# Causal latent attention with rotary positions and a two-expert routed MLP

A Trainium2 kernel in raw Bass, and a series of changes to it. Each change is traced through the code, then its result is given.

Eight batches of 512 tokens go through normalisation, rotary projection, causal attention in four groups of four heads, and a routed expert layer. Each engine walks its own list `ORDER[engine]`, made from the places, costs and prerequisites in agenda. The Tensor engine writes jobs into a ring of six PSUM banks: `take` waits until the slot's earlier job is drained, and `slot_full` with `JOB_AT` tells the Vector or Scalar engine that a job is complete. Projected q and k are split into a rounded part and a remainder, written by DMA to `q_image` and `k_image`, and read back as 32-row strips, one per head, with mask rows and two rows for the negated maximum. Counting semaphores such as `lo_ready`, `q_written`, `strips_in` and `pv_done` order the buffers between engines and DMAs.

## The inputs

The reference program's inputs, by name, type and shape:

~~~text
L0_attn_x: float32 [8, 512, 128]
L0_attn_wq: float32 [128, 128]
L0_attn_w_down: float32 [128, 64]
L0_attn_wk_up: float32 [64, 128]
L0_attn_wv_up: float32 [64, 128]
L0_attn_wo: float32 [128, 128]
L0_ffn_rw1: float32 [128, 128]
L0_ffn_rb1: float32 [128]
L0_ffn_rw2: float32 [128, 8]
L0_ffn_rb2: float32 [8]
L0_ffn_ew1: float32 [8, 128, 256]
L0_ffn_eb1: float32 [8, 256]
L0_ffn_ew2: float32 [8, 256, 128]
L0_ffn_eb2: float32 [8, 128]
~~~

## The kernel

This version passes the check below. Parts that the changes do not touch are left out, as marked.

~~~python
from contextlib import ExitStack
import numpy as np
import concourse.bass as bass
from concourse import mybir
F32 = mybir.dt.float32
F32R = mybir.dt.float32r
I32 = mybir.dt.int32
ALU = mybir.AluOpType
ACT = mybir.ActivationFunctionType
AX = mybir.AxisListType.X
P = 128
B, T, E = 8, 512, 128
H, D = 16, 8
L = E // 2
PAGE = 32
NE, HID = 8, 256
TT = T // P
NG = 4
GH = H // NG
HALVES = HID // P
NL1 = NE * HALVES
NSTEP = NG * 3
NEXP = NSTEP * 2
MAXIMA = tuple((tiles, first) for tiles in ((0, 1), (2,), (3,)) for first in (0, 2))
NM = len(MAXIMA)
NMAX = NG * NM
SCALE = float(np.float32(1.0) / np.sqrt(np.float32(D)))
BIG = float(2.0 ** 100)
EPS = 1e-5
MASK0, MAX0 = 96, 96 + 3 * TT
MAX_SLOT = 8
STRIP = P // GH
DATA, MASKED, WIDE = 3 * D, STRIP - 2, T + 2 * P
NTOP = 11
NBANK = 6
BT = B * TT
ROWS = 256
NTILE = (2 * B * T + NE * (ROWS - 1)) // ROWS
MAX_FILL = B * T // ROWS
BURST = 4
W_RING = 2 * BURST
NBURST = -(-NTILE // BURST)
WPACK = HID + HALVES * E + E + HALVES
B2, B1 = HID + HALVES * E, HID + HALVES * E + E
ZERO = 4 * TT * E
CHUNK = 3
NCHUNK = -(-2 * BT // CHUNK)
EARLY = 6
NPACK, NZERO, NCONST = 6, 5, 11
ROUTED = (0, 1, 4, B)
BANKS = {"x_cols": 1, "proj": 2, "values": 1, "router": 1, "logits": 1, "max": 2, "scores": 2, "neg_max": 2, "out_rows": 2,
         "out_cols": 1, "project": 1, "ranks": 2, "slots_in": 2, "layer1": 2, "layer2": 2}
ENGINES = ("pe", "act", "dve", "sp", "pool")
AT = dict(proj=(-0.59, -0.39, 0.57, 1.45, 1.65, 2.45), router=(0.15, 0.12), read=-2.2, max=-1.71, max_step=0.1, neg=-1.38, pv=0.64,
          stats=-1.88, route=2.42, scatter=4, burst=(11.23, 1.28), load=0.94, gather=23)
LOOK, DRIFT = 16, 0.09
HELD = {"act": 3, "dve": 2}
O_COPY = "act"
SPLIT = ("dve",) * B
def tiles_of(burst):
    return range(BURST * burst, min(NTILE, BURST * burst + BURST))
def chunk_of(c):
    return range(CHUNK * c, min(2 * BT, CHUNK * c + CHUNK))
def last_chunk(b):
    return (2 * TT * b + 2 * TT - 1) // CHUNK
def group_of(b):
    return max(k for k, lo in enumerate(ROUTED) if lo <= b)
def pv_at(n):
    return ("pe", ("pv", *divmod(min(n, NSTEP * B - 1), NSTEP)))
def agenda():
    todo = []
    def add(place, engine, step, cost, *after):
        todo.append((place, len(todo), engine, step, cost, after))
    def job(place, step, cost, drain, drain_cost, *after, drain_after=()):
        add(place, "pe", step, cost, *after)
        add(place, drain, step, drain_cost, (("pe", step), 0.2), *drain_after)
    def chunk(kind, place, first, c, *after):
        add(place, "pool", (kind, c, 0), 1.27 * len(chunk_of(c)), (pv_at(first + c), 0.2), *after)
    add(-2, "pe", ("prep", 0, 0), 7.2)
# ... lines 80 to 82 left out
    add(-1.87, "dve", ("consts", 0, 0), 0.9, (("dve", ("split", 0, 1)), 0))
    for k, lo in enumerate(ROUTED[1:-1]):
        cols = TT * (ROUTED[k + 2] - lo)
        add(AT["stats"] + 0.01 * k, "dve", ("stats", lo, 0), 0.2 * cols + 1.3, (("dve", ("split", 0, 1)), 0))
        add(AT["stats"] + 0.01 * k, "pool", ("stats", lo, 0), 0.17 * cols + 0.5, (("dve", ("stats", lo, 0)), 0.1))
    for k in range(NZERO):
        add(0.1 + 0.2 * k, "act", ("zero", k, 0), 0.7)
    for k in range(NPACK):
        add((-1.89, -1.88)[k] if k < HALVES else 0.8 * k - 0.4, "act", ("pack", k, 0), (6.0, 4.0)[k] if k < HALVES else 1.3)
    for b in range(B):
        w0, before = NG * b, NSTEP * b - 1
        routing = -1.9 if b == 0 else AT["router"][0] + AT["router"][1] * b
        xn = ("act", ("norm", b, 0)) if b else ("dve", ("norm", 0, 0))
        if b:
            add(routing - 0.01, "act", ("norm", b, 0), 1.55, (("pool", ("stats", ROUTED[group_of(b)], 0)), 0.1))
        job(routing, ("x_cols", b, 0), 0.5, "act", 0.62, (xn, 0.1),
            *([(("pe", ("router", b - 1, 0)), 0)] if b >= 2 else []))
        r_at = routing + 0.01 if b else min(-0.95, AT["router"][0])
        job(r_at, ("router", b, 0), 0.95, "act", 0.7, (("act", ("x_cols", b, 0)), 0.1),
            *([(("pe", ("logits", b - 2, 0)), 0)] if b >= 2 else []))
        job(r_at + 0.01, ("logits", b, 0), 0.9, "dve", 0.2, (("act", ("router", b, 0)), 0.1))
        first = [w0 - NG + p for p in AT["proj"]] if b else (0, -1.89, -1.89, -1.88, -1.88, -1.86)
        if b:
            job(first[0], ("x_cols", b, 1), 0.5, "act", 0.62, (xn, 0.1),
                *([(("pe", ("values", b - 2, 0)), 0)] if b >= 2 else []))
        x_t = ("act", ("x_cols", b, 1 if b else 0))
        for which in range(2):
            job(first[1 + which], ("proj", b, which), 1.9, "dve", 1.24, (x_t, 0.1), (("dve", ("prep", 0, 0)), 0.1),
                *([(("pe", ("proj", b, 0)), 0)] if which else []),
                drain_after=[((SPLIT[b - 1], ("split", b - 1, which)), 0.1)] if b else [(("dve", ("prep", 0, 0)), 0)])
        for which in range(2):
            engine = SPLIT[b]
            add(first[3 + which], engine, ("split", b, which), 2.8 if engine == "pool" else 1.85, (("dve", ("proj", b, which)), 0.1),
                *([((engine, ("split", b, 0)), 0)] if which else []),
                *([(("sp", ("write", b - 1, which)), 2.5)] if b else []))
            add(first[3 + which], "sp", ("write", b, which), (3.9, 1.95)[which], ((engine, ("split", b, which)), 0.1),
                *([(("sp", ("read", b - 1, NG - 1)), 2.5)] if b else []))
        job(w0 - 0.2, ("values", b, 0), 0.95, "dve", 0.7, (x_t, 0.1), *([(pv_at(before), 0.2)] if b else []))
        for g in range(NG):
            at = w0 + g
            add(first[5] + (AT["read"] + g if b else 0.01 * g), "sp", ("read", b, g), 1.3,
                *[(("sp", ("write", b, which)), 2.5) for which in range(2)],
                *([(pv_at(NSTEP * (b - 2) + 3 * g + 2), 0.2)] if b >= 2 else []))
            for m, (tiles, _) in enumerate(MAXIMA):
                job(at + AT["max"] + AT["max_step"] * m, ("max", b, NM * g + m), 0.34,
                    "dve", sum(2 * (i + 1) * P / 960 + 0.1 for i in tiles) + 0.07, (("sp", ("read", b, g)), 2.5))
            add(at + AT["neg"], "dve", ("negate", b, g), 0.37, (("dve", ("max", b, NM * g + NM - 1)), 0.05), (("dve", ("consts", 0, 0)), 0),
                *([(("dve", ("neg_max", *divmod(w0 + g - 2, NG))), 0)] if w0 + g >= 2 else []))
            job(at + AT["neg"] + 0.01, ("neg_max", b, g), 0.7, "dve", 0.87, (("dve", ("negate", b, g)), 0.1))
            for j in range(3):
                n = 3 * g + j
                for half in range(2):
                    job(at + j / 3 + 0.08 * half, ("scores", b, 2 * n + half), 0.32 if j == 1 else 0.36, "act",
                        0.82 if j else 1.03, (("dve", ("neg_max", b, g)), 0.1),
                        *([(("act", ("exp_table", 0, 0)), 0)] if b == n == 0 else []),
                        drain_after=[(pv_at(NSTEP * b + n - 2), 0.2)] if NSTEP * b + n >= 2 else ())
                add(at + j / 3 + AT["pv"], "pe", ("pv", b, n), (0.95, 0.75, 0.9)[j], (("act", ("scores", b, 2 * n + 1)), 0.1),
                    *([(("dve", ("values", b, 0)), 0.1)] if n == 0 else []),
                    *([((O_COPY, ("o_copy", *divmod(w0 + g - 2, NG))), 0.1)] if j == 0 and w0 + g >= 2 else []))
            add(at + 2 / 3 + AT["pv"] + 0.02, O_COPY, ("o_copy", b, g), 0.6, (("pe", ("pv", b, 3 * g + 2)), 0.2),
                *([(("dve", ("out_rows", b - 1, 1)), 0)] if b else []))
        for half in range(2):
            job(w0 + NG + 0.4 + 0.02 * half, ("out_rows", b, half), 0.95, "dve", 0.8, ((O_COPY, ("o_copy", b, NG - 1)), 0.1))
        job(w0 + NG + 0.8, ("out_cols", b, 0), 0.5, "act", 0.62, (("dve", ("out_rows", b, 1)), 0.1))
        job(w0 + NG + 1.1, ("project", b, 0), 0.95, "act", 0.62, (("act", ("out_cols", b, 0)), 0.1))
        add(w0 + NG + 1.15, "sp", ("s_out", b, 0), 0.65, (("act", ("project", b, 0)), 0.1))
    add(-0.3, "act", ("exp_table", 0, 0), 1.3, *[(("act", ("router", b, 0)), 0) for b in range(B)])
# ... lines 150 to 244 left out
ORDER, PLACE, FREED, DONE = program()
JOB_AT = {s: j for j, s in enumerate(s for s in ORDER["pe"] if s[0] in BANKS)}
def counts():
    count = {}
    for steps in ORDER.values():
        seen = {}
        for s in steps:
            seen[s[0]] = seen.get(s[0], 0) + 1
            assert count.setdefault(s, seen[s[0]]) == seen[s[0]] or s[0] not in BANKS, s
    return count
COUNT = counts()
def build(nc, x, wq, w_down, wk_up, wv_up, wo, rw1, rb1, rw2, rb2, ew1, eb1, ew2, eb2,
          cos_t, sin_t, ident_c, key_rows, query_rows, head_mask, rank_c, out):
    ctx = ExitStack()
    with ctx:
        def sb(name, shape, dt=F32):
            return ctx.enter_context(nc.sbuf_tensor(name, shape, dt))
        def sem(name):
            return ctx.enter_context(nc.semaphore(name))
        def dram(name, shape):
            return nc.dram_tensor(name, shape, F32).ap()
# ... lines 266 to 338 left out
        ring = ctx.enter_context(nc.psum_tensor("ring", [P, NBANK, T], F32))
        wide = [ctx.enter_context(nc.psum_tensor(f"wide{i}", [P, T], F32)) for i in range(2)]
# ... lines 341 to 367 left out
        done_of = {"x_cols": x_col_ready, "proj": rope_ready, "values": v_ready, "router": r_ready, "logits": logits_read,
                   "max": max_done, "scores": exp_done, "neg_max": neg_rows_ready, "out_rows": rows_ready,
                   "out_cols": o_t_ready, "project": s_ready, "ranks": ranks_read, "slots_in": slots_ready,
                   "layer1": hidden_ready, "layer2": y_ready}
        def take(pe, step):
            prev = FREED[step]
            if prev:
                pe.wait_ge(done_of[prev[0]], COUNT[prev])
            return ring[:, PLACE[step], :]
        def wait_full(eng, step):
            eng.wait_ge(slot_full, JOB_AT[step] + 1)
            return ring[:, PLACE[step], :]
        def x_of(b, n):
            return x_route if b and n == 0 else x_col[:, b % 2, :]
        def walk(engine, do):
            for kind, b, n in ORDER[engine]:
                do[kind](b, n)
        def halves_of(burst, q):
            return [k % BURST for k in tiles_of(burst) if k % BURST // 2 == q]
        block = ctx.enter_context(nc.Block())
        @block.sync
        def _(sp):
            tokens = x.rearrange("b (t p) e -> p b t e", p=P)
            tiles = x_all.rearrange("p (b t) e -> p b t e", b=B)
            sp.dma_start(tiles[:, 0], tokens[:, 0]).then_inc(s_x0, 16)
            sp.dma_start(ident[:], ident_c).then_inc(s_att_w, 16)
            sp.dma_start(w_in[:, 0, :], wq).then_inc(s_att_w, 16)
            sp.dma_start(w_in[:, 1, 0:L], w_down).then_inc(s_kv_w, 16)
# ... lines 396 to 401 left out
            for t in range(TT):
                sp.dma_start(tiles[:, 1:B, t, :], tokens[:, 1:B, t]).then_inc(s_x, 16)
            sp.dma_start(rank[:], rank_c.partition_broadcast(P)).then_inc(s_rw, 16)
            sp.dma_start(rb2_bc[:], rb2.partition_broadcast(P)).then_inc(s_rw, 16)
            sp.dma_start(w_in[:, 2, :], rw1).then_inc(s_rw, 16)
            sp.dma_start(w_in[:, 3, :], wo).then_inc(s_rw, 16)
            sp.dma_start(rw2_sb[:], rw2).then_inc(s_rw, 16)
            sp.dma_start(rb1_col[:], rb1.unsqueeze(1), allow_slow_non_contiguous=True).then_inc(s_rw, 16)
            two, ones_at, zeros_at = 2 * P, slice(3 * TT, 3 * TT + 2), slice(3 * TT + MAX_SLOT, 3 * TT + MAX_SLOT + 2)
            def constant(image, rows, cols, from_rows, which, first):
                n = cols.stop - cols.start
                source = rounded[from_rows, which, first:first + n].bitcast(F32)
                sp.dma_start(image[:, rows, cols].rearrange("h x t -> x h t"),
                             source.unsqueeze(1).to_broadcast([source.shape[0], H, n])).then_inc(image_ready, 16)
# ... lines 416 to 424 left out
            constant(q_image, slice(MASKED, STRIP), slice(T, WIDE), zeros_at, 0, 0)
            def write(b, which):
                sp.wait_ge(hi_ready, 2 * b + which + 1)
                if b >= 1:
# ... lines 429 to 431 left out
                for slot, rows in ((0, hi), (1, hi), (2, lo)) if which else ((0, hi), (2, hi), (1, lo)):
                    if rows is lo:
                        sp.wait_ge(lo_ready, 2 * b + which + 1)
                    at = slice(D * slot, D * slot + D)
                    if which:
                        sp.dma_start(k_image[:, at, :], rows).then_inc(k_written, 16)
                    else:
                        sp.dma_start(q_image[:, at, 0:T], rows).then_inc(q_written, 16)
                        sp.dma_start(q_image[:, at, T:WIDE], rows[:, 2 * P:T]).then_inc(q_written, 16)
            def read(b, g):
                if b == g == 0:
                    sp.wait_ge(image_ready, 16 * NCONST)
                if b >= 2:
                    sp.wait_ge(pv_done, NSTEP * (b - 2) + 3 * g + 3)
                sp.wait_ge(q_written, 96 * b + 96)
                sp.dma_start(q_strip[:, b % 2, g, :].bitcast(F32),
                             q_image[GH * g:GH * g + GH].rearrange("h x t -> (h x) t")).then_inc(strips_in[b % 2][g], 16)
                sp.wait_ge(k_written, 48 * b + 48)
                sp.dma_start(k_strip[:, b % 2, g, :].bitcast(F32),
                             k_image[GH * g:GH * g + GH].rearrange("h x t -> (h x) t")).then_inc(strips_in[b % 2][g], 16)
# ... lines 452 to 463 left out
            def store_rows(burst, _):
                sp.wait_ge(y_ready, 2 * burst + 2)
                for k in tiles_of(burst):
                    sp.dma_start(y_rows[ROWS * k:ROWS * k + ROWS, :].rearrange("(a p) d -> p a d", p=P),
                                 y_out[:, k % BURST, :, :]).then_inc(y_stored, 16)
            def s_out(b, _):
                sp.wait_ge(s_ready, b + 1)
                sp.dma_start(s_rows[b], s_sb[:].rearrange("p t e -> p (t e)")).then_inc(s_stored, 16)
            def fetch(b, _):
                if b == 0:
                    sp.wait_ge(y_ready, 2 * NBURST)
                    sp.wait_ge(q_written, 96 * B)
                    sp.wait_ge(k_written, 48 * B)
                sp.wait_ge(s_stored, 16 * b + 16)
                sp.dma_start(s_all[:, TT * b:TT * b + TT, :].rearrange("p t e -> p (t e)"), s_rows[b]).then_inc(fetched[b], 16)
                half = rope_t[:].rearrange("p a c t -> p (a c) t") if b < NG else last_x
                sp.dma_start(half[:, b % NG, :].rearrange("p (t e) -> p t e", e=E), tokens[:, b]).then_inc(x_again[b], 16)
            def result(b, _):
                sp.wait_ge(result_ready, b + 1)
                sp.dma_start(out[b].rearrange("(t p) e -> p t e", p=P), s_all[:, TT * b:TT * b + TT, :]).then_inc(stored, 16)
# ... lines 484 to 487 left out
        def _(pe):
            mm, turned = nc.tensor.matmul, nc.tensor.transpose
            def prep(b, n):
                pe.wait_ge(s_att_w, 32)
                pe.wait_ge(s_kv_w, 48)
                turned(wide[0][0:L, 0:E], w_in[:, 1, 0:L], ident[:]).then_inc(prep_pe, 1)
                pe.wait_ge(prep_act, 1)
                mm(wide[0][:, 0:2 * E], wd_t, kv_up, start=True, stop=True).then_inc(prep_pe, 1)
            def x_cols(b, n):
                pe.wait_ge(xn_ready, b + 1)
                ps = take(pe, ("x_cols", b, n))
                for t in range(TT):
                    last = turned(ps[:, 0, t * P:(t + 1) * P], xn[:, TT * b + t, :], ident[:])
                last.then_inc(slot_full, 1)
            def proj(b, which):
                pe.wait_ge(x_col_ready, COUNT[("x_cols", b, 1 if b else 0)])
                if b == 0:
                    pe.wait_ge(prep_dve, 2)
                ps = take(pe, ("proj", b, which))
                for term in range(2):
                    last = mm(ps[:, term, :], w_att[:, 2 * which + term, :], x_col[:, b % 2, :], start=True, stop=True)
                last.then_inc(slot_full, 1)
            def values(b, n):
                pe.wait_ge(x_col_ready, COUNT[("x_cols", b, 1 if b else 0)])
                ps = take(pe, ("values", b, n))
                for t in range(TT):
                    last = mm(ps[:, 0, t * E:(t + 1) * E], x_col[:, b % 2, t * P:(t + 1) * P], w_v[:], start=True, stop=True)
                last.then_inc(slot_full, 1)
            def router(b, n):
                pe.wait_ge(x_col_ready, COUNT[("x_cols", b, 0)])
                if b == 0:
                    pe.wait_ge(s_rw, 16 * 6)
                ps = take(pe, ("router", b, n))
                mm(ps[:, 0, :], w_in[:, 2, :], x_of(b, n), start=True, stop=True).then_inc(slot_full, 1)
            def logits(b, n):
                pe.wait_ge(r_ready, b + 1)
                ps = take(pe, ("logits", b, n))
                for t in range(TT):
                    last = mm(ps[:, 0, t * NE:(t + 1) * NE], r_act[:, b % 2, t * P:(t + 1) * P], rw2_sb[:], start=True, stop=True)
                last.then_inc(slot_full, 1)
            def ranks(b, n):
                pe.wait_ge(counted, 1)
                ps = take(pe, ("ranks", b, n))
                mm(ps[:, 0, 0:BT * NE], ones[:], lg[:, 2].rearrange("p t e -> p (t e)"), start=True, stop=False)
                mm(ps[:, 0, 0:BT * NE], before[:], lg[:, 9].rearrange("p t e -> p (t e)"), start=False, stop=True)
                mm(ps[:, 1, 0:NE], ones[:], lg[:, 2, BT - 1, :], start=True, stop=True).then_inc(slot_full, 1)
            def max_scores(b, m):
                g, (tiles, first) = m // NM, MAXIMA[m % NM]
                if m % NM == 0:
                    pe.wait_ge(strips_in[b % 2][g], 32 * (b // 2) + 32)
                ps = take(pe, ("max", b, m))
                for part in range(2):
                    i, keys = tiles[part % len(tiles)], slice(0, 2 * P) if tiles[0] == 0 or part == 0 else slice(2 * P, T)
                    queries = i * P if keys.start == 0 else T + (i - 2) * P
                    for r in range(2):
                        rows = slice(STRIP * (first + r), STRIP * (first + r) + MASKED)
                        last = mm(ps[:, r, 2 * P * part:2 * P * part + 2 * P], q_strip[rows, b % 2, g, queries:queries + P],
                                  k_strip[rows, b % 2, g, keys], start=True, stop=True)
                last.then_inc(slot_full, 1)
            def neg_max_t(b, g):
                pe.wait_ge(neg_ready, NG * b + g + 1)
                ps = take(pe, ("neg_max", b, g)).rearrange("p a t -> p (a t)")
                for k, i in enumerate((0, 1, 2, 3, 2, 3)):
                    last = turned(ps[:, k * P:(k + 1) * P], neg_max[:, g % 2, i, :], ident[:])
                last.then_inc(slot_full, 1)
            def scores(b, e):
                n, half = divmod(e, 2)
                g, j = divmod(n, 3)
                if j == 0 and half == 0:
                    pe.wait_ge(neg_rows_ready, NG * b + g + 1)
                ps = take(pe, ("scores", b, e))
                keys = (j,) if j < 2 else (3, 2)
                for k, tile in enumerate(keys):
                    for r in range(2):
                        rows = slice(STRIP * (2 * half + r), STRIP * (2 * half + r) + STRIP)
                        to, queries = (slice(j * P, T), slice(j * P, T)) if j < 2 else (slice(2 * P * k, 2 * P * k + 2 * P), slice(T, WIDE))
                        last = mm(ps[:, r, to], k_strip[rows, b % 2, g, tile * P:(tile + 1) * P],
                                  q_strip[rows, b % 2, g, queries], start=True, stop=True)
                last.then_inc(slot_full, 1)
            def pv(b, n):
                g, j = divmod(n, 3)
                if n == 0:
                    pe.wait_ge(v_ready, b + 1)
                    if b == 0:
                        pe.wait_ge(prep_dve, 3)
                if j == 0 and NG * b + g >= 2:
                    pe.wait_ge(o_done, NG * b + g - 1)
                pe.wait_ge(exp_done, NEXP * b + 2 * n + 2)
                parts = ((j, j * P, j * P),) if j < 2 else ((2, 2 * P, 2 * P), (3, P, 3 * P))
                for tile, src, dst in parts:
                    for r in range(GH):
                        last = mm(wide[g % 2][32 * r:32 * r + 32, dst:T], v_cols[:, tile, GH * g + r, :],
                                  probs[:, n % 2, r, src:src + T - dst], start=(tile == 0), stop=(tile == TT - 1),
                                  skip_group_check=True)
                last.then_inc(pv_done, 1)
            def out_rows(b, half):
                if half == 0:
                    pe.wait_ge(o_done, NG * b + NG)
                ps = take(pe, ("out_rows", b, half))
                for k in range(2):
                    for g in range(NG):
                        i = 2 * half + k
                        last = turned(ps[:, k, g * P:(g + 1) * P], o_cols[:, g, i * P:(i + 1) * P], ident[:])
                last.then_inc(slot_full, 1)
            def out_cols(b, n):
                pe.wait_ge(rows_ready, 2 * b + 2)
                ps = take(pe, ("out_cols", b, n))
                for t in range(TT):
                    last = turned(ps[:, 0, t * P:(t + 1) * P], o_rows[:, t, :], ident[:])
                last.then_inc(slot_full, 1)
            def project(b, n):
                pe.wait_ge(o_t_ready, b + 1)
                ps = take(pe, ("project", b, n))
                for t in range(TT):
                    last = mm(ps[:, 0, t * E:(t + 1) * E], o_t[:, t * P:(t + 1) * P], w_in[:, 3, :], start=True, stop=True)
                last.then_inc(slot_full, 1)
            def slots_in(burst, n):
                for k in tiles_of(burst):
                    pe.wait_ge(w_in_ring[k % W_RING], 32 * (k // W_RING) + 32)
                ps = take(pe, ("slots_in", burst, n))
                for k in tiles_of(burst):
                    for a in range(2):
                        at = ROWS * (k % BURST) + P * a
                        last = turned(ps[:, at // T, at % T:at % T + P], slots[:, k % W_RING, a, :], ident[:])
                last.then_inc(slot_full, 1)
# ... lines 613 to 635 left out
        def _(act):
            copy, activation = nc.scalar.copy, nc.scalar.activation
            loads = [0]
            def load_table(func):
                if loads[0]:
                    act.wait_ge(act_step, loads[0])
                loads[0] += 1
                activation(table_out[:], table_in[:], func).then_inc(act_step, 1)
            def silu_table(b, n):
                load_table(ACT.Silu)
            def exp_table(b, n):
                load_table(ACT.Exp)
            def prep(b, n):
                act.wait_ge(prep_pe, 1)
                copy(wd_t, wide[0][0:L, 0:E]).then_inc(prep_act, 1)
                act.wait_ge(prep_dve, 1)
                load_table(ACT.Silu)
            def pack(k, n):
                if k < HALVES:
                    act.dma_start(w_pack[:, :, B1 + k:B1 + k + 1], eb1[:, k * P:(k + 1) * P].unsqueeze(2),
                                  allow_slow_non_contiguous=True).then_inc(s_pack, 16)
                elif k < 2 * HALVES:
                    f = k - HALVES
# ... lines 659 to 664 left out
            def zero(k, n):
                if k == 0:
                    act.wait_ge(prep_pool, 3)
                per = NTILE * ROWS // P * E
                blank, flat = pair_in[:].rearrange("p a c n -> p (a c n)"), slot_rows.rearrange("(p r) d -> p (r d)", p=P)
                n = min(ZERO, per - ZERO * k)
                act.dma_start(flat[:, ZERO * k:ZERO * k + n], blank[:, 0:n]).then_inc(zeroed, 16)
            def norm(b, n):
                act.wait_ge(shift_ready, group_of(b))
                for t in range(TT * b, TT * b + TT):
                    last = activation(xn[:, t, :], x_all[:, t, :], ACT.Identity, scale=rstd[:, t:t + 1],
                                      bias=shift[:, t:t + 1])
                last.then_inc(xn_ready, 1)
            def x_cols(b, n):
                ps = wait_full(act, ("x_cols", b, n))
                copy(x_of(b, n), ps[:, 0, :]).then_inc(x_col_ready, 1)
            def router(b, n):
                if b == 0:
                    act.wait_ge(s_rw, 16 * 6)
                ps = wait_full(act, ("router", b, n))
                activation(r_act[:, b % 2, :], ps[:, 0, :], ACT.Silu, bias=rb1_col[:]).then_inc(r_ready, 1)
            def gap(b, n):
                act.wait_ge(gap_ready, 1)
                activation(top[:, 5, :], top[:, 4, :], ACT.Tanh, scale=0.5).then_inc(tanh_ready, 1)
            def o_copy(b, g):
                if b >= 1:
                    act.wait_ge(rows_ready, 2 * b)
                act.wait_ge(pv_done, NSTEP * b + 3 * g + 3)
                copy(o_cols[:, g, :], wide[g % 2][:]).then_inc(o_done, 1)
            def scores(b, e):
                n, half = divmod(e, 2)
                lo = (0, P, P)[n % 3]
                if NSTEP * b + n >= 2:
                    act.wait_ge(pv_done, NSTEP * b + n - 1)
                ps = wait_full(act, ("scores", b, e))
                activation(probs[:, n % 2, 2 * half:2 * half + 2, lo:T], ps[:, :, lo:T], ACT.Exp,
                           scale=SCALE).then_inc(exp_done, 1)
            def out_cols(b, n):
                ps = wait_full(act, ("out_cols", b, n))
                copy(o_t[:], ps[:, 0, :]).then_inc(o_t_ready, 1)
            def project(b, n):
                ps = wait_full(act, ("project", b, n))
                if b >= 1:
                    act.wait_ge(s_stored, 16 * b)
                copy(s_sb[:].rearrange("p t e -> p (t e)"), ps[:, 0, :]).then_inc(s_ready, 1)
            def slots_in(burst, n):
                ps = wait_full(act, ("slots_in", burst, n))
                width = ROWS * len(tiles_of(burst))
                copy(slots_t[:, 0:width], ps[:].rearrange("p a t -> p (a t)")[:, 0:width]).then_inc(slots_ready, 1)
            def layer1(burst, q):
                ps = wait_full(act, ("layer1", burst, q))
                for c in halves_of(burst, q):
                    for f in range(HALVES):
                        last = activation(hidden[:, c, f, :], ps[:, c % 2, f * ROWS:(f + 1) * ROWS], ACT.Silu,
                                          bias=w_ring[:, BURST * (burst % 2) + c, B1 + f:B1 + f + 1])
                last.then_inc(hidden_ready, 1)
            def gate(b, n):
                act.wait_ge(mixed, b + 1)
                activation(xn[:, TT * b:TT * b + TT, :], xn[:, TT * b:TT * b + TT, :], ACT.Silu).then_inc(gated, 1)
# ... lines 724 to 728 left out
        def _(dve):
            V = nc.vector
            tt, ts, stt, reduce = V.tensor_tensor, V.tensor_scalar, V.scalar_tensor_tensor, V.tensor_reduce
            steps = [0]
            def link(ins):
                ins.then_inc(dve_step, 1)
                steps[0] += 1
                dve.wait_ge(dve_step, steps[0])
            V.memset(half_exp[:], -0.5)
            V.memset(table_in[:], 0.0)
            V.memset(ones[:], 1.0).then_inc(prep_dve, 1)
            def prep(b, n):
                dve.wait_ge(s_att_w, 32)
                V.tensor_copy(w_att[:, 0, :], w_in[:, 0, :])
# ... lines 743 to 750 left out
                ins.then_inc(prep_dve, 1)
            def consts(b, n):
                dve.wait_ge(prep_pool, 3)
                V.memset(v_cols[:, :, :, D:D + 1], 1.0).then_inc(prep_dve, 1)
            def row_stats(first, n):
                lo, hi = (TT * b for b in ROUTED[group_of(first):group_of(first) + 2])
                if first:
# ... lines 758 to 768 left out
                ts(mean[:, cut], mv[:, 0, cut], 0.5, None, ALU.mult)
                if first:
                    ts(mean_neg[:, cut], mv[:, 0, cut], -0.5, None, ALU.mult)
                ts(mv[:, 3, cut], mv[:, 2, cut], 1.0 / E, EPS, ALU.mult, ALU.add)
                link(tt(mv[:, 4, cut], mv[:, 1, cut], mv[:, 1, cut], ALU.mult))
                stt(out=var_eps[:, cut], in0=mv[:, 4, cut], scalar=0.25, in1=mv[:, 3, cut], op0=ALU.mult,
                    op1=ALU.add).then_inc(var_ready, 1)
            def norm(b, n):
                dve.wait_ge(rstd_ready, 1)
                for t in range(TT):
                    ins = ts(xn[:, t, :], x_all[:, t, :], mean[:, t:t + 1], rstd[:, t:t + 1], ALU.subtract, ALU.mult)
                ins.then_inc(xn_ready, 1)
            def proj(b, which):
                ps = wait_full(dve, ("proj", b, which))
                if b == 0 and which == 0:
                    dve.wait_ge(s_table, 32)
                if b >= 1:
                    dve.wait_ge(lo_ready, 2 * b - 1 + which)
                tt(rope_t[:, which], ps[:], turn[:], ALU.mult).then_inc(rope_ready, 1)
            def split(b, which):
                if b >= 1 and which == 0:
                    dve.wait_ge(lo_ready, 2 * b)
                dve.wait_ge(rope_ready, 2 * b + which + 1)
                tt(roped[:, which, :], rope_t[:, which, 0, :], rope_t[:, which, 1, :],
                   ALU.add).then_inc(roped_ready, 1)
                if b >= 1:
                    dve.wait_ge(q_written if which == 0 else k_written, (96, 48)[which] * b)
                dve.wait_ge(roped_ready, 2 * b + which + 1)
                V.tensor_copy(roped_hi[:, which, :], roped[:, which, :]).then_inc(hi_ready, 1)
                dve.wait_ge(hi_ready, 2 * b + which + 1)
                tt(roped_lo[:, which, :], roped[:, which, :], roped_hi[:, which, :].bitcast(F32),
                   ALU.subtract).then_inc(lo_ready, 1)
            def max_scores(b, m):
                g, (tiles, first) = m // NM, MAXIMA[m % NM]
                ps = wait_full(dve, ("max", b, m))
                for part, i in enumerate(tiles):
                    last = reduce(row_max[:, g, i, first:first + 2], ps[:, :, 2 * P * part:2 * P * part + (i + 1) * P], AX, ALU.max)
                last.then_inc(max_done, 1)
            def negate(b, g):
                rows = neg_max[:, g % 2].rearrange("p t (r x) -> p t r x", x=STRIP)
                dve.wait_ge(max_done, NMAX * b + NM * (g + 1))
                if NG * b + g >= 2:
                    dve.wait_ge(neg_rows_ready, NG * b + g - 1)
                link(ts(rows[:, :, :, MASKED].bitcast(F32R), row_max[:, g], -1.0, None, ALU.mult))
                stt(out=rows[:, :, :, MASKED + 1].bitcast(F32R), in0=row_max[:, g], scalar=-1.0,
                    in1=rows[:, :, :, MASKED], op0=ALU.mult, op1=ALU.subtract).then_inc(neg_ready, 1)
            def neg_max_t(b, g):
                ps = wait_full(dve, ("neg_max", b, g))
                strip = q_strip[:, b % 2, g, :]
                tt(strip, strip.bitcast(F32), ps.rearrange("p a t -> p (a t)")[:, 0:WIDE], ALU.add).then_inc(neg_rows_ready, 1)
            def values(b, n):
                ps = wait_full(dve, ("values", b, n))
                if b >= 1:
                    dve.wait_ge(pv_done, NSTEP * b)
                V.tensor_copy(v_cols[:, :, :, 0:D],
                              ps[:, 0, :].rearrange("p (t h d) -> p t h d", t=TT, h=H)).then_inc(v_ready, 1)
            def out_rows(b, half):
                ps = wait_full(dve, ("out_rows", b, half))
                cols = ps[:].rearrange("p k (h c) -> p k h c", h=H)
                two = slice(2 * half, 2 * half + 2)
                link(V.reciprocal(inv_sum[:, two, :], cols[:, :, :, D]))
                tt(o_rows[:, two, :].rearrange("p k (h d) -> p k h d", h=H), cols[:, :, :, 0:D],
                   inv_sum[:, two, :].unsqueeze(3).to_broadcast([P, 2, H, D]), ALU.mult).then_inc(rows_ready, 1)
            def over_experts(ap):
                return ap.unsqueeze(2).to_broadcast([P, BT, NE])
            def logits(b, n):
                ps = wait_full(dve, ("logits", b, n))
                if b == 0:
                    dve.wait_ge(s_rw, 16 * 6)
                tt(lg[:, 0, TT * b:TT * b + TT], ps[:, 0, 0:TT * NE].rearrange("p (t e) -> p t e", e=NE),
                   rb2_bc[:].unsqueeze(1).to_broadcast([P, TT, NE]), ALU.add).then_inc(logits_read, 1)
# ... lines 840 to 856 left out
            def gap(b, n):
                tt(top[:, 4, :], top[:, 1, :], top[:, 0, :], ALU.subtract).then_inc(gap_ready, 1)
# ... lines 859 to 869 left out
            def ranks(b, n):
# ... lines 871 to 875 left out
                link(tt(fills_sb, per_e[:, 0].unsqueeze(2).to_broadcast([P, NE, MAX_FILL]),
                        steps16[:].unsqueeze(1).to_broadcast([P, NE, MAX_FILL]), ALU.is_gt))
                reduce(per_e[:, 1], fills_sb, AX, ALU.add).then_inc(ranks_read, 1)
                dve.wait_ge(ranks_read, 1)
                source, shift = per_e[:, 1], 1
# ... lines 881 to 887 left out
            def places(b, n):
# ... lines 889 to 896 left out
                link(reduce(tile_f[:], ends, AX, ALU.add))
                ts(tile_e[:], tile_f[:], float(NE - 1), None, ALU.min).then_inc(tiles_ready, 1)
            def weights(b, n):
                dve.wait_ge(tanh_ready, 1)
                ts(pair_w[:, 0, :], top[:, 5, :], -0.5, 0.5, ALU.mult, ALU.add)
                ts(pair_w[:, 1, :], top[:, 5, :], 0.5, 0.5, ALU.mult, ALU.add).then_inc(weights_ready, 1)
            def layer2(burst, q):
                ps = wait_full(dve, ("layer2", burst, q))
                if burst >= 1:
                    dve.wait_ge(y_stored, 16 * BURST * burst)
                for c in halves_of(burst, q):
                    last = tt(y_out[:, c], ps[:, c % 2, 0:ROWS].rearrange("p (a d) -> p a d", a=2),
                              w_ring[:, BURST * (burst % 2) + c, B2:B2 + E].unsqueeze(1).to_broadcast([P, 2, E]), ALU.add)
                last.then_inc(y_ready, 1)
# ... lines 911 to 939 left out
        def _(pool):
            G = nc.gpsimd
            G.iota(lane[:], pattern=[[1, P]], base=0, channel_multiplier=0, allow_small_or_imprecise_dtypes=True)
            G.iota(lane_of[:], pattern=[[0, 1]], base=0, channel_multiplier=1, allow_small_or_imprecise_dtypes=True)
            G.iota(steps16[:], pattern=[[ROWS, MAX_FILL]], base=0, channel_multiplier=0,
                   allow_small_or_imprecise_dtypes=True)
            G.iota(tile_no[:], pattern=[[1, NTILE]], base=0, channel_multiplier=0,
                   allow_small_or_imprecise_dtypes=True)
            def row_stats(first, n):
                pool.wait_ge(var_ready, group_of(first) + 1)
                pool.wait_ge(prep_dve, 1)
                lo, hi = (TT * b for b in ROUTED[group_of(first):group_of(first) + 2])
                cut = slice(lo, hi)
                G.tensor_tensor(rstd[:, cut], var_eps[:, cut], half_exp[:, cut], ALU.pow).then_inc(rstd_ready, 1)
                if first:
                    pool.wait_ge(rstd_ready, group_of(first) + 1)
                    G.tensor_tensor(shift[:, cut], mean_neg[:, cut], rstd[:, cut], ALU.mult).then_inc(shift_ready, 1)
            def split(b, which):
                if which == 0:
                    pool.wait_ge(lo_ready, 2 * b)
                pool.wait_ge(rope_ready, 2 * b + which + 1)
                G.tensor_tensor(roped[:, which, :], rope_t[:, which, 0, :], rope_t[:, which, 1, :],
                                ALU.add).then_inc(roped_ready, 1)
                pool.wait_ge(q_written if which == 0 else k_written, (96, 48)[which] * b)
                pool.wait_ge(roped_ready, 2 * b + which + 1)
                G.tensor_copy(roped_hi[:, which, :], roped[:, which, :]).then_inc(hi_ready, 1)
                pool.wait_ge(hi_ready, 2 * b + which + 1)
                G.tensor_tensor(roped_lo[:, which, :], roped[:, which, :], roped_hi[:, which, :].bitcast(F32),
                                ALU.subtract).then_inc(lo_ready, 1)
            def scatter(c, n):
                if c == 0:
                    pool.wait_ge(place_ready, 1)
                    pool.wait_ge(zeroed, 16 * NZERO)
                    pool.wait_ge(xn_ready, B)
                pool.wait_ge(pv_done, 3 * AT["scatter"] + c + 1)
                for t, which in (divmod(k, 2) for k in chunk_of(c)):
                    G.indirect_dma_start(slot_rows, bass.IndirectOffsetOnAxis(ap=place[:, which, t:t + 1], axis=0),
                                         xn[:, t, :], None).then_inc(scattered, 16)
            def gather(c, n):
                if c == 0:
                    pool.wait_ge(y_stored, 16 * NTILE)
                pool.wait_ge(pv_done, min(3 * AT["gather"] + c, NSTEP * B - 1) + 1)
                for k in chunk_of(c):
                    at, which = divmod(k, 2)
                    b, t = divmod(at, TT)
                    if k % (2 * TT) == 0 and b >= 2:
                        pool.wait_ge(mixed, b - 1)
                    G.indirect_dma_start(pair_in[:, b % 2, which, t * E:(t + 1) * E], None, y_rows,
                                         bass.IndirectOffsetOnAxis(ap=place[:, which, at:at + 1],
                                                                   axis=0)).then_inc(pairs_in[b % 2], 16)
            row_stats(0, 0)
            G.memset(neg_max[:], 0.0).then_inc(prep_pool, 1)
            G.memset(v_cols[:], 0.0).then_inc(prep_pool, 1)
            G.memset(pair_in[:], 0.0).then_inc(prep_pool, 1)
            walk("pool", {"stats": row_stats, "split": split, "scatter": scatter, "gather": gather})
_INS = ["L0_attn_x", "L0_attn_wq", "L0_attn_w_down", "L0_attn_wk_up", "L0_attn_wv_up", "L0_attn_wo",
        "L0_ffn_rw1", "L0_ffn_rb1", "L0_ffn_rw2", "L0_ffn_rb2", "L0_ffn_ew1", "L0_ffn_eb1", "L0_ffn_ew2",
        "L0_ffn_eb2"]
def shape_constants():
    inv = 1.0 / 10000.0 ** (np.arange(0, D, 2, dtype=np.float32) / D)
    ang = np.outer(np.arange(T, dtype=np.float32), inv)
    spread = lambda a: np.ascontiguousarray(np.tile(np.repeat(a.T.astype(np.float32), 2, axis=0), (H, 1)))
# ... lines 1002 to 1018 left out
def kernel(**inputs):
# ... lines 1020 to 1023 left out
    for name, a in [(n, np.ascontiguousarray(inputs[n])) for n in _INS] + list(shape_constants().items()):
        arrays[f"in_{name}"] = a
        args.append(nc.dram_tensor(f"in_{name}", a.shape, mybir.dt.from_np(a.dtype), kind="ExternalInput").ap())
    args.append(nc.dram_tensor("out_0", (B, T, E), F32, kind="ExternalOutput").ap())
# ... lines 1028 to 1030 left out
~~~

## The check

Each version is built for the chip and then run in the instruction-level simulator with its race detector on. The run must end, and the outputs must be finite and agree with the reference within bounds. A version can fail by a data race (a PSUM bank conflict among them), a semaphore race, a deadlock, NaN or inf, wrong values, a read of memory that it has not written, or a refusal by the build. The simulator fills memory that was never written with NaN and refuses most reads of bytes that still belong to an earlier tile.

## Change 1, to the kernel above

~~~diff
--- before.py
+++ after.py
@@ -546,9 +546,9 @@
                 last.then_inc(slot_full, 1)
             def neg_max_t(b, g):
                 pe.wait_ge(neg_ready, NG * b + g + 1)
-                ps = take(pe, ("neg_max", b, g)).rearrange("p a t -> p (a t)")
-                for k, i in enumerate((0, 1, 2, 3, 2, 3)):
-                    last = turned(ps[:, k * P:(k + 1) * P], neg_max[:, g % 2, i, :], ident[:])
+                ps = take(pe, ("neg_max", b, g))
+                for i in range(TT):
+                    last = turned(ps[:, 0, i * P:(i + 1) * P], neg_max[:, g % 2, i, :], ident[:])
                 last.then_inc(slot_full, 1)
             def scores(b, e):
                 n, half = divmod(e, 2)
@@ -556,13 +556,12 @@
                 if j == 0 and half == 0:
                     pe.wait_ge(neg_rows_ready, NG * b + g + 1)
                 ps = take(pe, ("scores", b, e))
-                keys = (j,) if j < 2 else (3, 2)
-                for k, tile in enumerate(keys):
+                for tile in (j,) if j < 2 else (3, 2):
+                    at = tile * P if tile < 3 else P
                     for r in range(2):
-                        rows = slice(STRIP * (2 * half + r), STRIP * (2 * half + r) + STRIP)
-                        to, queries = (slice(j * P, T), slice(j * P, T)) if j < 2 else (slice(2 * P * k, 2 * P * k + 2 * P), slice(T, WIDE))
-                        last = mm(ps[:, r, to], k_strip[rows, b % 2, g, tile * P:(tile + 1) * P],
-                                  q_strip[rows, b % 2, g, queries], start=True, stop=True)
+                        rows = slice(STRIP * (2 * half + r), STRIP * (2 * half + r) + MASKED + 1)
+                        last = mm(ps[:, r, at:at + T - tile * P], k_strip[rows, b % 2, g, tile * P:(tile + 1) * P],
+                                  q_strip[rows, b % 2, g, tile * P:T], start=True, stop=True)
                 last.then_inc(slot_full, 1)
             def pv(b, n):
                 g, j = divmod(n, 3)
~~~

The change makes the PE's neg_max_t write four transposes into the first bank of its slot, and makes scores read q_strip columns tile * P:T through MASKED + 1 rows. Two things are to be checked: whether the mask rows in those columns hide later keys of tiles 2 and 3, and whether all WIDE columns of ps that the DVE's neg_max_t adds hold defined, safely ordered values.

A strip has 32 rows: `DATA` = 24 rows of q or k, mask rows 24 to 29, and the negated maximum in rows 30 and 31. `ones_at` begins at row `3 * TT`, so the masks take 12 rows, three per key tile, and a strip column has room for six, two key tiles. max_scores pairs columns 0:T with keys 0 to 255 and `T:WIDE`, the second copy of queries 256 to 511, with keys 256 to 511. The changed scores pairs key tiles 2 and 3 with `q_strip[rows, b % 2, g, tile * P:T]`. Query 256 there carries the masks of tiles 0 and 1, which hide nothing from it, so keys 288 to 383 stay visible.

PE writes 512 columns of a two-bank slot, and the DVE adds 768. `take` and `wait_full` order the add. The 256 leftover columns land in `T:WIDE`, which max_scores has finished with, since negate waits for `max_done`, and which scores no longer reads.

The fault is therefore the mask: queries 256 to 511 give weight to later keys of their own tile, and pv sums wrong values.

Verdict: it gives wrong values.

Result: the version gave wrong values.

~~~text
output 0 (8, 512, 128): relative error 2.028e-02 (under 2e-2 is asked for); farthest at (2, 304, 115): 0.5910884737968445 for -0.4034050703048706
~~~

## Change 2, to the kernel above

~~~diff
--- before.py
+++ after.py
@@ -56,7 +56,6 @@
 LOOK, DRIFT = 16, 0.09
 HELD = {"act": 3, "dve": 2}
 O_COPY = "act"
-SPLIT = ("dve",) * B
 def tiles_of(burst):
     return range(BURST * burst, min(NTILE, BURST * burst + BURST))
 def chunk_of(c):
@@ -109,13 +108,13 @@
         for which in range(2):
             job(first[1 + which], ("proj", b, which), 1.9, "dve", 1.24, (x_t, 0.1), (("dve", ("prep", 0, 0)), 0.1),
                 *([(("pe", ("proj", b, 0)), 0)] if which else []),
-                drain_after=[((SPLIT[b - 1], ("split", b - 1, which)), 0.1)] if b else [(("dve", ("prep", 0, 0)), 0)])
+                drain_after=[(("dve", ("split", b - 1, which)), 0.1)] if b else [(("dve", ("prep", 0, 0)), 0)])
         for which in range(2):
-            engine = SPLIT[b]
-            add(first[3 + which], engine, ("split", b, which), 2.8 if engine == "pool" else 1.85, (("dve", ("proj", b, which)), 0.1),
+            engine = "dve"
+            add(first[3 + which], engine, ("split", b, which), 0.72, (("dve", ("proj", b, which)), 0.1),
                 *([((engine, ("split", b, 0)), 0)] if which else []),
                 *([(("sp", ("write", b - 1, which)), 2.5)] if b else []))
-            add(first[3 + which], "sp", ("write", b, which), (3.9, 1.95)[which], ((engine, ("split", b, which)), 0.1),
+            add(first[3 + which], "sp", ("write", b, which), 0.65, ((engine, ("split", b, which)), 0.1),
                 *([(("sp", ("read", b - 1, NG - 1)), 2.5)] if b else []))
         job(w0 - 0.2, ("values", b, 0), 0.95, "dve", 0.7, (x_t, 0.1), *([(pv_at(before), 0.2)] if b else []))
         for g in range(NG):
@@ -124,11 +123,11 @@
                 *[(("sp", ("write", b, which)), 2.5) for which in range(2)],
                 *([(pv_at(NSTEP * (b - 2) + 3 * g + 2), 0.2)] if b >= 2 else []))
             for m, (tiles, _) in enumerate(MAXIMA):
-                job(at + AT["max"] + AT["max_step"] * m, ("max", b, NM * g + m), 0.34,
+                job(at + AT["max"] + AT["max_step"] * m, ("max", b, NM * g + m), (0.3, 0.3, 0.36)[m // 2],
                     "dve", sum(2 * (i + 1) * P / 960 + 0.1 for i in tiles) + 0.07, (("sp", ("read", b, g)), 2.5))
-            add(at + AT["neg"], "dve", ("negate", b, g), 0.37, (("dve", ("max", b, NM * g + NM - 1)), 0.05), (("dve", ("consts", 0, 0)), 0),
+            add(at + AT["neg"], "dve", ("negate", b, g), 0.2, (("dve", ("max", b, NM * g + NM - 1)), 0.05), (("dve", ("consts", 0, 0)), 0),
                 *([(("dve", ("neg_max", *divmod(w0 + g - 2, NG))), 0)] if w0 + g >= 2 else []))
-            job(at + AT["neg"] + 0.01, ("neg_max", b, g), 0.7, "dve", 0.87, (("dve", ("negate", b, g)), 0.1))
+            job(at + AT["neg"] + 0.01, ("neg_max", b, g), 0.5, "dve", 0.68, (("dve", ("negate", b, g)), 0.1))
             for j in range(3):
                 n = 3 * g + j
                 for half in range(2):
@@ -782,17 +781,13 @@
                 ps = wait_full(dve, ("proj", b, which))
                 if b == 0 and which == 0:
                     dve.wait_ge(s_table, 32)
-                if b >= 1:
+                if b >= 2:
                     dve.wait_ge(lo_ready, 2 * b - 1 + which)
                 tt(rope_t[:, which], ps[:], turn[:], ALU.mult).then_inc(rope_ready, 1)
             def split(b, which):
-                if b >= 1 and which == 0:
-                    dve.wait_ge(lo_ready, 2 * b)
                 dve.wait_ge(rope_ready, 2 * b + which + 1)
                 tt(roped[:, which, :], rope_t[:, which, 0, :], rope_t[:, which, 1, :],
                    ALU.add).then_inc(roped_ready, 1)
-                if b >= 1:
-                    dve.wait_ge(q_written if which == 0 else k_written, (96, 48)[which] * b)
                 dve.wait_ge(roped_ready, 2 * b + which + 1)
                 V.tensor_copy(roped_hi[:, which, :], roped[:, which, :]).then_inc(hi_ready, 1)
                 dve.wait_ge(hi_ready, 2 * b + which + 1)
@@ -955,8 +950,8 @@
                     pool.wait_ge(rstd_ready, group_of(first) + 1)
                     G.tensor_tensor(shift[:, cut], mean_neg[:, cut], rstd[:, cut], ALU.mult).then_inc(shift_ready, 1)
             def split(b, which):
-                if which == 0:
-                    pool.wait_ge(lo_ready, 2 * b)
+                if b == 1 and which == 0:
+                    pool.wait_ge(lo_ready, 2)
                 pool.wait_ge(rope_ready, 2 * b + which + 1)
                 G.tensor_tensor(roped[:, which, :], rope_t[:, which, 0, :], rope_t[:, which, 1, :],
                                 ALU.add).then_inc(roped_ready, 1)
~~~

The change fixes split on the Vector engine, alters several agenda costs, and drops waits on lo_ready, q_written and k_written in proj and split. Two things are to be checked: whether the DMAs of write(b - 1, which) have read roped_hi and roped_lo before split(b, which) overwrites them, and whether split(0, which) has finished with rope_t and roped before batch 1 overwrites them.

write(b - 1, 0) issues six DMAs, 96 on `q_written`; write(b - 1, 1) issues three, 48 on `k_written`. read(b - 1, 0) loads its strips only at `q_written` 96 * b and `k_written` 48 * b. PE's max_scores waits for those two loads on `strips_in`, and the DVE's max_scores waits for that job on `slot_full`. The agenda gives this drain place NG * (b - 1) - 1.71 and split(b, 0) place NG * (b - 1) + 1.45 on the same engine. With the steps walked in the order of these places, dve has passed a wait that all nine DMAs precede when split(b, which) overwrites `roped_hi` and `roped_lo`.

split(0, which) reads `rope_t` in its add, then dve itself waits for `roped_ready` 1 + which. proj(1, which) stands behind that split through `drain_after`, so the add is complete. From batch 2, proj waits for `lo_ready` 2 * b - 1 + which, which counts split(b - 1, which). The last reader of `roped` is the subtraction; write(0, which) waits for its `lo_ready` before the remainder's DMA, which precedes the same max drain.

Verdict: it passes the check.

Result: the version passed the check.

## Change 3, on top of change 2

~~~diff
--- before.py
+++ after.py
@@ -21,7 +21,7 @@
 NL1 = NE * HALVES
 NSTEP = NG * 3
 NEXP = NSTEP * 2
-MAXIMA = tuple((tiles, first) for tiles in ((0, 1), (2,), (3,)) for first in (0, 2))
+MAXIMA = ((0, (0, 1, 2, 3)), (1, (0, 1, 2, 3)), (2, (0, 1)), (2, (2, 3)), (3, (0, 1)), (3, (2, 3)))
 NM = len(MAXIMA)
 NMAX = NG * NM
 SCALE = float(np.float32(1.0) / np.sqrt(np.float32(D)))
@@ -96,7 +96,7 @@
             add(routing - 0.01, "act", ("norm", b, 0), 1.55, (("pool", ("stats", ROUTED[group_of(b)], 0)), 0.1))
         job(routing, ("x_cols", b, 0), 0.5, "act", 0.62, (xn, 0.1),
             *([(("pe", ("router", b - 1, 0)), 0)] if b >= 2 else []))
-        r_at = routing + 0.01 if b else min(-0.95, AT["router"][0])
+        r_at = routing + 0.01 if b else -0.95
         job(r_at, ("router", b, 0), 0.95, "act", 0.7, (("act", ("x_cols", b, 0)), 0.1),
             *([(("pe", ("logits", b - 2, 0)), 0)] if b >= 2 else []))
         job(r_at + 0.01, ("logits", b, 0), 0.9, "dve", 0.2, (("act", ("router", b, 0)), 0.1))
@@ -108,13 +108,13 @@
         for which in range(2):
             job(first[1 + which], ("proj", b, which), 1.9, "dve", 1.24, (x_t, 0.1), (("dve", ("prep", 0, 0)), 0.1),
                 *([(("pe", ("proj", b, 0)), 0)] if which else []),
-                drain_after=[(("dve", ("split", b - 1, which)), 0.1)] if b else [(("dve", ("prep", 0, 0)), 0)])
+                drain_after=[(("pool" if b > 1 else "dve", ("split", b - 1, which)), 0.1)] if b else [(("dve", ("prep", 0, 0)), 0)])
         for which in range(2):
-            engine = "dve"
-            add(first[3 + which], engine, ("split", b, which), 0.72, (("dve", ("proj", b, which)), 0.1),
+            engine = "pool" if b else "dve"
+            add(first[3 + which], engine, ("split", b, which), 2.8 if b else 1.85, (("dve", ("proj", b, which)), 0.1),
                 *([((engine, ("split", b, 0)), 0)] if which else []),
                 *([(("sp", ("write", b - 1, which)), 2.5)] if b else []))
-            add(first[3 + which], "sp", ("write", b, which), 0.65, ((engine, ("split", b, which)), 0.1),
+            add(first[3 + which], "sp", ("write", b, which), (3.9, 1.95)[which], ((engine, ("split", b, which)), 0.1),
                 *([(("sp", ("read", b - 1, NG - 1)), 2.5)] if b else []))
         job(w0 - 0.2, ("values", b, 0), 0.95, "dve", 0.7, (x_t, 0.1), *([(pv_at(before), 0.2)] if b else []))
         for g in range(NG):
@@ -122,12 +122,12 @@
             add(first[5] + (AT["read"] + g if b else 0.01 * g), "sp", ("read", b, g), 1.3,
                 *[(("sp", ("write", b, which)), 2.5) for which in range(2)],
                 *([(pv_at(NSTEP * (b - 2) + 3 * g + 2), 0.2)] if b >= 2 else []))
-            for m, (tiles, _) in enumerate(MAXIMA):
-                job(at + AT["max"] + AT["max_step"] * m, ("max", b, NM * g + m), (0.3, 0.3, 0.36)[m // 2],
-                    "dve", sum(2 * (i + 1) * P / 960 + 0.1 for i in tiles) + 0.07, (("sp", ("read", b, g)), 2.5))
-            add(at + AT["neg"], "dve", ("negate", b, g), 0.2, (("dve", ("max", b, NM * g + NM - 1)), 0.05), (("dve", ("consts", 0, 0)), 0),
+            for m, (i, heads) in enumerate(MAXIMA):
+                job(at + AT["max"] + AT["max_step"] * m, ("max", b, NM * g + m), 0.34,
+                    "dve", len(heads) * (i + 1) * P / 960 + 0.17, (("sp", ("read", b, g)), 2.5))
+            add(at + AT["neg"], "dve", ("negate", b, g), 0.37, (("dve", ("max", b, NM * g + NM - 1)), 0.05), (("dve", ("consts", 0, 0)), 0),
                 *([(("dve", ("neg_max", *divmod(w0 + g - 2, NG))), 0)] if w0 + g >= 2 else []))
-            job(at + AT["neg"] + 0.01, ("neg_max", b, g), 0.5, "dve", 0.68, (("dve", ("negate", b, g)), 0.1))
+            job(at + AT["neg"] + 0.01, ("neg_max", b, g), 0.7, "dve", 0.87, (("dve", ("negate", b, g)), 0.1))
             for j in range(3):
                 n = 3 * g + j
                 for half in range(2):
@@ -531,17 +531,18 @@
                 mm(ps[:, 0, 0:BT * NE], before[:], lg[:, 9].rearrange("p t e -> p (t e)"), start=False, stop=True)
                 mm(ps[:, 1, 0:NE], ones[:], lg[:, 2, BT - 1, :], start=True, stop=True).then_inc(slot_full, 1)
             def max_scores(b, m):
-                g, (tiles, first) = m // NM, MAXIMA[m % NM]
+                g, (i, heads) = m // NM, MAXIMA[m % NM]
                 if m % NM == 0:
                     pe.wait_ge(strips_in[b % 2][g], 32 * (b // 2) + 32)
                 ps = take(pe, ("max", b, m))
-                for part in range(2):
-                    i, keys = tiles[part % len(tiles)], slice(0, 2 * P) if tiles[0] == 0 or part == 0 else slice(2 * P, T)
-                    queries = i * P if keys.start == 0 else T + (i - 2) * P
-                    for r in range(2):
-                        rows = slice(STRIP * (first + r), STRIP * (first + r) + MASKED)
-                        last = mm(ps[:, r, 2 * P * part:2 * P * part + 2 * P], q_strip[rows, b % 2, g, queries:queries + P],
-                                  k_strip[rows, b % 2, g, keys], start=True, stop=True)
+                per_bank = len(heads) // 2
+                for part in range(2 if i >= 2 else 1):
+                    for n in range(len(heads)):
+                        k = n // 2 + per_bank * (n % 2)
+                        rows = slice(STRIP * heads[k], STRIP * heads[k] + MASKED)
+                        tile, at = (T // P + i - 2 if part else i), 2 * T // len(heads) * k + 2 * P * part
+                        last = mm(ps[:, at // T, at % T:at % T + 2 * P], q_strip[rows, b % 2, g, tile * P:(tile + 1) * P],
+                                  k_strip[rows, b % 2, g, 2 * P * part:2 * P * part + 2 * P], start=True, stop=True)
                 last.then_inc(slot_full, 1)
             def neg_max_t(b, g):
                 pe.wait_ge(neg_ready, NG * b + g + 1)
@@ -794,11 +795,9 @@
                 tt(roped_lo[:, which, :], roped[:, which, :], roped_hi[:, which, :].bitcast(F32),
                    ALU.subtract).then_inc(lo_ready, 1)
             def max_scores(b, m):
-                g, (tiles, first) = m // NM, MAXIMA[m % NM]
-                ps = wait_full(dve, ("max", b, m))
-                for part, i in enumerate(tiles):
-                    last = reduce(row_max[:, g, i, first:first + 2], ps[:, :, 2 * P * part:2 * P * part + (i + 1) * P], AX, ALU.max)
-                last.then_inc(max_done, 1)
+                g, (i, heads) = m // NM, MAXIMA[m % NM]
+                ps = wait_full(dve, ("max", b, m)).rearrange("p a (c w) -> p (a c) w", w=2 * T // len(heads))
+                reduce(row_max[:, g, i, heads[0]:heads[-1] + 1], ps[:, :, 0:(i + 1) * P], AX, ALU.max).then_inc(max_done, 1)
             def negate(b, g):
                 rows = neg_max[:, g % 2].rearrange("p t (r x) -> p t r x", x=STRIP)
                 dve.wait_ge(max_done, NMAX * b + NM * (g + 1))
~~~

The change moves split to GpSimd from batch 1 on, alters agenda costs, and regroups MAXIMA so that one max job covers one query tile for two or four heads. Two things are to be checked: whether max_scores puts each head's scores where reduce reads them, without row strips colliding in a bank, and whether rope_t and roped pass between dve and pool in order.

The first job is `(0, (0, 1, 2, 3))`: four heads, `per_bank` = 2, one part. For n = 0, 1, 2, 3 the line `k = n // 2 + per_bank * (n % 2)` gives heads 0, 2, 1, 3, and `at` is 256 * k: 0, 512, 256, 768. reduce views the slot in pieces of w = 256, so each head's scores lie where it reads them. But heads 0 and 1 both write the slot's first bank, columns 0:256 and 256:512. Their operands sit on rows 0:30 and 32:62, two row tiles, and each output spans all 128 partitions. Head 2's matmul between them goes to the other bank and no wait stands in the loop. The Trainium skill, in "PSUM — Partial Sum Buffer", states that row tiles of one tiling mode writing the same bank and quadrant collide unless software orders them; disjoint columns do not help.

`rope_t` and `roped` pass in order: pool waits for `lo_ready` 2 at batch 1 and for `rope_ready` at each split, and proj waits for `lo_ready` from batch 2.

The collision comes with the first max job, between heads 0 and 1.

Verdict: it fails with a data race.

Result: the version failed with a data race.

~~~text
PsumBankConflict: PSUM bank conflict (core 0): PE WRITE(ring) and the earlier PE WRITE(ring) both use PSUM bank 4, partitions 0-31, and nothing orders them: the earlier instruction is PE instruction #20 and engine PE is only synchronized with PE instructions through #11. PSUM collision: two Tensor Engine matmuls from different row tiles (stationary operands at SBUF partitions 0 and 32, tiling mode 32x128) write the same PSUM bank quadrant (partitions 0-127 and 0-127) without ordering. The PE array runs different row tiles of one tiling mode concurrently; on trn2 this is NRT error 1004 (PSUM_COLLISION) at 4 or more fp32 columns per matmul and silently wrong sums at 1-2 columns. Order the two with a semaphore wait, or put them on different banks. (neuron-cc's scheduler fences such pairs, in a pass concourse does not run; Tile serializes the accesses to each PSUM bank.)
[cut]
~~~

## Change 4, on top of change 2

~~~diff
--- before.py
+++ after.py
@@ -781,13 +781,17 @@
                 ps = wait_full(dve, ("proj", b, which))
                 if b == 0 and which == 0:
                     dve.wait_ge(s_table, 32)
-                if b >= 2:
+                if b >= 1:
                     dve.wait_ge(lo_ready, 2 * b - 1 + which)
                 tt(rope_t[:, which], ps[:], turn[:], ALU.mult).then_inc(rope_ready, 1)
             def split(b, which):
+                if b >= 1 and which == 0:
+                    dve.wait_ge(lo_ready, 2 * b)
                 dve.wait_ge(rope_ready, 2 * b + which + 1)
                 tt(roped[:, which, :], rope_t[:, which, 0, :], rope_t[:, which, 1, :],
                    ALU.add).then_inc(roped_ready, 1)
+                if b >= 1:
+                    dve.wait_ge(q_written if which == 0 else k_written, (96, 48)[which] * b)
                 dve.wait_ge(roped_ready, 2 * b + which + 1)
                 V.tensor_copy(roped_hi[:, which, :], roped[:, which, :]).then_inc(hi_ready, 1)
                 dve.wait_ge(hi_ready, 2 * b + which + 1)
@@ -950,8 +954,8 @@
                     pool.wait_ge(rstd_ready, group_of(first) + 1)
                     G.tensor_tensor(shift[:, cut], mean_neg[:, cut], rstd[:, cut], ALU.mult).then_inc(shift_ready, 1)
             def split(b, which):
-                if b == 1 and which == 0:
-                    pool.wait_ge(lo_ready, 2)
+                if which == 0:
+                    pool.wait_ge(lo_ready, 2 * b)
                 pool.wait_ge(rope_ready, 2 * b + which + 1)
                 G.tensor_tensor(roped[:, which, :], rope_t[:, which, 0, :], rope_t[:, which, 1, :],
                                 ALU.add).then_inc(roped_ready, 1)
~~~

The change puts the waits on lo_ready back into proj and both split functions, and those on q_written and k_written back into the Vector engine's split, keeping the agenda's costs. Two things are to be checked: whether write(b - 1, which) can complete without any dve step ordered behind split(b, which), and whether ORDER["dve"] places the splits of batch b - 1 ahead of the proj and split steps that wait for their lo_ready.

split(b, which) now stops dve before its tensor_copy until `q_written` reaches 96 * b or `k_written` 48 * b. Those counts are the six and three DMAs of each write up to batch b - 1. write(b - 1, which) waits for `hi_ready` and `lo_ready` at 2 * b - 1 + which, both posted by split(b - 1, which). The agenda puts it behind read(b - 2, NG - 1), whose `pv_done` wait names batch b - 4, and near s_out(b - 3), which needs out_rows(b - 3) at place NG * (b - 2) + 0.4. split(b, 0) has place NG * (b - 1) + 1.45, so these steps need nothing of dve behind it.

proj(b, which) waits for `lo_ready` 2 * b - 1 + which, whose last increment is split(b - 1, which)'s; `drain_after` lists exactly that split. split(b, 0) waits for 2 * b, completed by split(b - 1, 1), which has place NG * (b - 2) + 1.65, or -1.88 for batch 0, and which also precedes proj(b, 1). dve has issued each awaited increment before it parks. Pool's function is never walked, because `engine = "dve"`.

Verdict: it passes the check.

Result: the version passed the check.

## Change 5, on top of change 2

~~~diff
--- before.py
+++ after.py
@@ -96,7 +96,7 @@
             add(routing - 0.01, "act", ("norm", b, 0), 1.55, (("pool", ("stats", ROUTED[group_of(b)], 0)), 0.1))
         job(routing, ("x_cols", b, 0), 0.5, "act", 0.62, (xn, 0.1),
             *([(("pe", ("router", b - 1, 0)), 0)] if b >= 2 else []))
-        r_at = routing + 0.01 if b else min(-0.95, AT["router"][0])
+        r_at = routing + 0.01 if b else -0.95
         job(r_at, ("router", b, 0), 0.95, "act", 0.7, (("act", ("x_cols", b, 0)), 0.1),
             *([(("pe", ("logits", b - 2, 0)), 0)] if b >= 2 else []))
         job(r_at + 0.01, ("logits", b, 0), 0.9, "dve", 0.2, (("act", ("router", b, 0)), 0.1))
@@ -108,13 +108,13 @@
         for which in range(2):
             job(first[1 + which], ("proj", b, which), 1.9, "dve", 1.24, (x_t, 0.1), (("dve", ("prep", 0, 0)), 0.1),
                 *([(("pe", ("proj", b, 0)), 0)] if which else []),
-                drain_after=[(("dve", ("split", b - 1, which)), 0.1)] if b else [(("dve", ("prep", 0, 0)), 0)])
+                drain_after=[(("pool" if b > 1 else "dve", ("split", b - 1, which)), 0.1)] if b else [(("dve", ("prep", 0, 0)), 0)])
         for which in range(2):
-            engine = "dve"
-            add(first[3 + which], engine, ("split", b, which), 0.72, (("dve", ("proj", b, which)), 0.1),
+            engine = "pool" if b else "dve"
+            add(first[3 + which], engine, ("split", b, which), 2.8 if b else 1.85, (("dve", ("proj", b, which)), 0.1),
                 *([((engine, ("split", b, 0)), 0)] if which else []),
                 *([(("sp", ("write", b - 1, which)), 2.5)] if b else []))
-            add(first[3 + which], "sp", ("write", b, which), 0.65, ((engine, ("split", b, which)), 0.1),
+            add(first[3 + which], "sp", ("write", b, which), (3.9, 1.95)[which], ((engine, ("split", b, which)), 0.1),
                 *([(("sp", ("read", b - 1, NG - 1)), 2.5)] if b else []))
         job(w0 - 0.2, ("values", b, 0), 0.95, "dve", 0.7, (x_t, 0.1), *([(pv_at(before), 0.2)] if b else []))
         for g in range(NG):
@@ -123,11 +123,11 @@
                 *[(("sp", ("write", b, which)), 2.5) for which in range(2)],
                 *([(pv_at(NSTEP * (b - 2) + 3 * g + 2), 0.2)] if b >= 2 else []))
             for m, (tiles, _) in enumerate(MAXIMA):
-                job(at + AT["max"] + AT["max_step"] * m, ("max", b, NM * g + m), (0.3, 0.3, 0.36)[m // 2],
+                job(at + AT["max"] + AT["max_step"] * m, ("max", b, NM * g + m), 0.34,
                     "dve", sum(2 * (i + 1) * P / 960 + 0.1 for i in tiles) + 0.07, (("sp", ("read", b, g)), 2.5))
-            add(at + AT["neg"], "dve", ("negate", b, g), 0.2, (("dve", ("max", b, NM * g + NM - 1)), 0.05), (("dve", ("consts", 0, 0)), 0),
+            add(at + AT["neg"], "dve", ("negate", b, g), 0.37, (("dve", ("max", b, NM * g + NM - 1)), 0.05), (("dve", ("consts", 0, 0)), 0),
                 *([(("dve", ("neg_max", *divmod(w0 + g - 2, NG))), 0)] if w0 + g >= 2 else []))
-            job(at + AT["neg"] + 0.01, ("neg_max", b, g), 0.5, "dve", 0.68, (("dve", ("negate", b, g)), 0.1))
+            job(at + AT["neg"] + 0.01, ("neg_max", b, g), 0.7, "dve", 0.87, (("dve", ("negate", b, g)), 0.1))
             for j in range(3):
                 n = 3 * g + j
                 for half in range(2):
~~~

The change moves split to GpSimd for every batch after the first and alters agenda costs, leaving the waits in the engine functions as they are. Two things are to be checked: whether proj(b, which) overwrites rope_t only after split(b - 1, which) has read it, and whether pool's split writes roped, roped_hi and roped_lo only after their earlier readers, including the write DMAs, have finished.

proj(1, which) writes `rope_t` without a `lo_ready` wait, and its `drain_after` names split(0, which), still on dve. That split adds from `rope_t` and then makes dve wait for `roped_ready` 1 + which, so the add is over before any later dve step. From batch 2, proj waits for `lo_ready` 2 * b - 1 + which. Batch 0 posts two increments and each pool split one, so this count includes split(b - 1, which), whose subtraction follows its own add through `roped_ready` and `hi_ready`.

At batch 1 pool waits for `lo_ready` 2: both dve splits have finished with `roped`. Later, pool waits for `rope_ready` 2 * b + which + 1, posted by the proj that waited for split(b - 1, which), so the subtraction has read `roped` and `roped_hi`. Before the tensor_copy, pool also waits for `q_written` 96 * b or `k_written` 48 * b, every DMA of write(b - 1, which). The Trainium skill, in "GPSIMD Engine Reference", says an awaited completion covers all eight cores. Both hand-overs are ordered.

Verdict: it passes the check.

Result: the version passed the check.
